# A change to a kernel

A Trainium2 kernel in raw Bass. Each change is traced through the code before it is run; then its result is given, and at the end why.

## The inputs

The reference program's inputs, by name, type and shape:

~~~text
L0_attn_q_x: float32 [8, 512, 256]
L0_attn_ln1_w: float32 [256]
L0_attn_ln1_b: float32 [256]
L0_attn_wq: float32 [256, 256]
L0_attn_bq: float32 [256]
L0_attn_wk: float32 [256, 256]
L0_attn_bk: float32 [256]
L0_attn_wv: float32 [256, 256]
L0_attn_bv: float32 [256]
L0_attn_wo: float32 [256, 256]
L0_attn_bo: float32 [256]
L0_attn_ln2_w: float32 [256]
L0_attn_ln2_b: float32 [256]
L0_attn_fc_w: float32 [256, 1024]
L0_attn_fc_b: float32 [1024]
L0_attn_proj_w: float32 [1024, 256]
L0_attn_proj_b: float32 [256]
L0_ffn_w_switch: float32 [256, 8]
L0_ffn_b_switch: float32 [8]
L0_ffn_w1: float32 [8, 256, 1024]
L0_ffn_b1: float32 [8, 1024]
L0_ffn_w2: float32 [8, 1024, 256]
L0_ffn_b2: float32 [8, 256]
~~~

## The kernel

This version passes the check below. Parts that the changes do not touch are left out, as marked.

~~~python
from collections import namedtuple
from contextlib import ExitStack
import concourse.bass as bass
from concourse import mybir
F32 = mybir.dt.float32
F32R = mybir.dt.float32r
BF16 = mybir.dt.bfloat16
I32 = mybir.dt.int32
ALU = mybir.AluOpType
ACT = mybir.ActivationFunctionType
AX = mybir.AxisListType.X
P = 128
# ... lines 13 to 20 left out
def build(nc, x_in, ln1_w, ln1_b, wq, bq, wk, bk, wv, bv, wo, bo, ln2_w, ln2_b,
          fc_w, fc_b, proj_w, proj_b, w_switch, b_switch, w1, b1, w2, b2, out):
    B, N, D = x_in.shape
# ... lines 24 to 26 left out
    KD = D // P
    HEADS = 16
    HD = D // HEADS
    HID = fc_w.shape[1]
    KM = HID // P
    E = b_switch.shape[0]
    CAP = int(CAP_FACTOR * T / E)
    SLOTS = E * CAP
    ST = CAP // P
    EH = w1.shape[2]
    KE = EH // P
# ... lines 38 to 41 left out
    BATCH = 4 * GROUP
# ... lines 43 to 46 left out
    table = nc.dram_tensor("table", [SLOTS, 2], F32).ap()
# ... lines 48 to 50 left out
    with ExitStack() as ctx:
        def sem(name):
            return ctx.enter_context(nc.semaphore(name))
        def sems(name, n):
            return [sem(f"{name}{i}") for i in range(n)]
        def tile(stack, name, shape, dt=F32):
            return stack.enter_context(nc.sbuf_tensor(name, shape, dt))
        def tiles(stack, name, n, shape, dt=F32):
            return [tile(stack, f"{name}{i}", shape, dt) for i in range(n)]
        def f32(ap):
            return ap.bitcast(F32)
        bank = [ctx.enter_context(nc.psum_tensor(f"bank{i}", [P, 512], F32)) for i in range(8)]
# ... lines 63 to 73 left out
        cols = tile(ctx, "cols", [P, col_rows])
        C_FCB = E * KE
        C_LN = C_FCB + KM
        BO, PB = 3 * D, 4 * D
        BIASES = 5 + E
        bias_rows = tile(ctx, "bias_rows", [P, BIASES * D], F32R)
        seen_sum = tile(ctx, "seen_sum", [P, 2, E], BF16)
        minus_half = tile(ctx, "minus_half", [P, GROUP])
        with ExitStack() as once:
            col_src = tile(once, "col_src", [col_rows, P])
            bias_raw = tile(once, "bias_raw", [BIASES, D])
# ... lines 85 to 89 left out
        down_w = tiles(ctx, "down_w", 2, [P, KM, D], F32R)
# ... lines 91 to 93 left out
        s_cols_src = sem("cols_src_loaded")
        s_bias_raw = sem("bias_raw_loaded")
# ... lines 96 to 101 stand in the diff
        s_mean, s_centred = sem("switch_mean"), sem("switch_centred")
# ... lines 103 to 111 left out
        s_piece = sems("piece_loaded", 4)
        s_whigh = sem("middle_high_made")
        s_wlow = sem("middle_low_made")
        s_bstat, s_broot, s_bturn, s_bfeat = sem("b_stats"), sem("b_roots"), sem("b_turned"), sem("b_features")
        s_blog, s_blge, s_blt = sem("b_logits"), sem("b_logits_out"), sem("b_logits_turned")
        s_bpick, s_bexp, s_bseen, s_bcount = sem("b_picked"), sem("b_exped"), sem("b_seen"), sem("b_counted")
        s_bdisp, s_bident, s_bfac, s_bmade = sem("b_dispatched"), sem("b_numbered"), sem("b_factors"), sem("b_passed")
# ... lines 119 to 129 left out
        def experts(stack, name, second, slots, source, target):
# ... lines 131 to 135 left out
            else:
                table = None
                slot = tile(stack, f"{n}_slot", [P, E * ST, 1], I32)[:]
                scale = tile(stack, f"{n}_scale", [P, E * ST, 1])[:]
# ... lines 140 to 151 left out
        with ExitStack() as phase:
            x_all = tile(phase, "x_all", [P, NT, D])
            tile(phase, "below_values", [P, 2, SETS, 32])
# ... lines 155 to 160 stand in the diff
            xt_a = [rows[:, s].rearrange("p (k t) -> p k t", k=KD) for rows in xa.buf.rows + xa.buf.unit[0:1]
                    for s in range(ST)]
            lgt_a = tiles(phase, "ra_lgt", 2, [P, P])
            stat_a = tile(phase, "ra_stat", [P, NT, 6])
            lg_a = tile(phase, "ra_lg", [P, NT, E])
            lgb_a = tile(phase, "ra_lgb", [P, NT, E])
            sub_a = tile(phase, "ra_sub", [P, NT, E])
# ... lines 168 to 172 left out
            PARTS, MARKS = 5, 6
# ... lines 174 to 184 left out
            id_i = tile(phase, "ra_id_i", [P, NT], I32)
        with ExitStack() as mid:
# ... lines 187 to 190 left out
            kvt = tile(mid, "kvt_", [P, 4, P])
# ... lines 192 to 198 stand in the diff
            z = tiles(mid, "z_", 5, [P, D])
# ... lines 200 to 203 left out
            ots = [tiles(mid, f"ots{i}_", 2, [P, D], F32R) for i in range(2)]
# ... lines 205 to 211 stand in the diff
            x2 = tile(mid, "x2_", [P, 2 * GROUP, D])
# ... lines 213 to 232 left out
        B_TURN, B_QK, B_V, B_ATT, B_KV, B_UP, B_DOWN = 0, 1, 2, 3, 4, 5, 6
# ... lines 234 to 236 left out
        s_znt, s_xnh, s_xnl = sem("zn_turned"), sem("xn_high"), sem("xn_low")
        s_qk, s_vv = sem("qk_projected"), sem("v_projected")
# ... lines 239 to 241 left out
        s_st1, s_kvt, s_kvturn, s_kv = sem("kv_t_summed"), sem("kv_t_copied"), sem("kv_turned"), sem("kv_copied")
        s_st2, s_att, s_ot = sem("att_summed"), sem("att_steps"), sem("o_turned")
        s_o, s_ol = sem("o_made"), sem("o_low")
        s_wo, s_xo, s_xr = sem("o_projected"), sem("xo_made"), sem("xr_made")
        s_hnt, s_hnh, s_hnl = sem("hn_turned"), sem("hn_high"), sem("hn_low")
        s_up, s_hid, s_hidl, s_down = sem("up_done"), sem("hid_made"), sem("hid_low"), sem("down_done")
# ... lines 248 to 252 left out
        def at(s, k):
            return s - k if 0 <= s - k < NT else None
# ... lines 255 to 259 left out
        def routed(s, after):
            found = [g for g in range(NG - 1) if logit_step(g) + after == s]
            return found[0] if found else None
# ... lines 263 to 277 left out
        pieces = [
# ... lines 279 to 281 left out
            (down_w, KM, [(proj_w, 0, D)]),
        ]
# ... lines 284 to 289 stand in the diff
            _, n, parts = pieces[i]
            return piece_raw[i % 2][:, 0:n * (parts[-1][1] + parts[-1][2])].rearrange("p (k n) -> p k n", k=n)
        def piece_cut(i, w, k, c, given):
            cut = w[:, k, c:c + D]
            if i == 0 and c == 0:
                return cut.rearrange("p (h d) -> p d h", h=HEADS) if given else cut.rearrange("p (d h) -> p d h", d=HD)
            return cut
        block = ctx.enter_context(nc.Block())
        @block.sync
        def _(sp):
# ... lines 300 to 334 left out
            for src, n in col_parts:
                sp.dma_start(col_src[row:row + n, :], src).then_inc(s_cols_src, 16)
                row += n
            for i, v in enumerate((bq, bk, bv, bo, proj_b)):
                sp.dma_start(bias_raw[i:i + 1, :], v.unsqueeze(0)).then_inc(s_bias_raw, 16)
            sp.dma_start(bias_raw[5:5 + E, :], b2).then_inc(s_bias_raw, 16)
            for c in range(PAIRS):
# ... lines 342 to 348 stand in the diff
                                     f32(part[:])).then_inc(s_bias_rows, 16)
                    for c in range(PAIRS):
                        load_weights(1, xa, c)
                store_quad(g)
            def read_table(ex):
# ... lines 354 to 359 stand in the diff
                    sp.dma_start(view[:, :, c:c + n], w.rearrange("(k p) n -> p k n", p=P)).then_inc(s_piece[i], 16)
            for u in range(E * PAIRS):
                x, j = divmod(u, PAIRS)
                if x + 2 < E:
                    load_weights(x + 2, xa, j)
# ... lines 365 to 368 left out
                elif LATE <= u < LATE + len(chunks):
# ... lines 370 to 375 stand in the diff
                sp.dma_start(x1[n % 8][:], mid_rows[n * P:(n + 1) * P, :]).then_inc(s_x[n % 8], 16)
# ... lines 377 to 395 left out
            def load_queries(n):
# ... lines 397 to 399 left out
                for t in range(8):
                    sp.dma_start(queries[i][t * HD:(t + 1) * HD, :, t * HEADS:(t + 1) * HEADS],
                                 qkv_rows[0, rows, :].rearrange(
                                     "(s t) (d h) -> t d s h", t=8, d=HD)[t]).then_inc(s_qin[i], 16)
# ... lines 404 to 408 left out
            for i in range(4):
# ... lines 410 to 415 stand in the diff
                if at(s, -2) is not None:
                    load_row(s + 2)
                if at(s, 2) is not None:
                    store_grids(s - 2)
                if at(s, 3) is not None:
# ... lines 421 to 449 left out
        def _(pool):
# ... lines 451 to 522 left out
            def run_experts(ex, between=None):
                load_rows(ex.first, ex)
                load_rows(ex.first + 1, ex)
                root_rows(ex.first, ex)
                load_rows(ex.first + 2, ex)
                for u in range(ex.first * PAIRS, ex.end * PAIRS + 2):
                    x, j = divmod(u, PAIRS)
                    if j == 0 and x + 1 < ex.end:
                        root_rows(x + 1, ex)
                    if u >= ex.first * PAIRS + 2:
                        px, pj = divmod(u - 2, PAIRS)
                        if pj == PAIRS - 1:
                            send_rows(px, ex)
                            if px + 3 < ex.end:
                                load_rows(px + 3, ex)
                            if between:
                                between(px)
# ... lines 540 to 580 left out
            def low_hidden(g, m):
# ... lines 582 to 585 left out
                pool.tensor_tensor(hids[1][u % 3][:], hid[u % 2][:], f32(hids[0][u % 3][:]),
                                   ALU.subtract).then_inc(s_hidl, 1)
            for i in range(4):
# ... lines 589 to 594 stand in the diff
                    low_hidden(g_up, 2 * j_up)
                if at(s, 5) is not None:
# ... lines 597 to 628 left out
        def _(act):
            def features(n, src):
                act.wait_ge(s_bturn, n + 1)
                if n >= GROUP:
                    act.wait_ge(s_blog, n // GROUP)
                act.copy(feat[n % GROUP][:], src[:, 0:D].rearrange("p (k t) -> p k t", k=KD)).then_inc(s_bfeat, 1)
            def logits_out_b(g, src):
                act.wait_ge(s_blog, g + 1)
                if g >= 1:
                    act.wait_ge(s_blt, g)
                act.copy(lgt_b[:], src[:, 0:P]).then_inc(s_blge, 1)
            def soften(g):
                act.wait_ge(s_bpick, 7 * g + 4)
                if g >= 2:
                    act.wait_ge(s_bdisp, 9 * (g - 2) + 2)
                act.activation(ex_b[g % 2][:], sub_b[g % 2][:], ACT.Exp).then_inc(s_bexp, 1)
# ... lines 645 to 672 left out
            def run_experts(ex, between=None):
                turn_rows(ex.first, ex)
                for u in range(ex.first * PAIRS, ex.end * PAIRS + 2):
                    x, j = divmod(u, PAIRS)
                    if x < ex.end:
                        relus(x, j, ex)
                        if j == 2 and x + 1 < ex.end:
                            turn_rows(x + 1, ex)
                    if x + 1 < ex.end:
                        high_weights(x + 1, ex, j)
                    if x < ex.end and between:
                        between(u)
# ... lines 685 to 717 left out
            act.copy(cols[:], bank[2][:, 0:col_rows]).then_inc(s_cols, 1)
# ... lines 719 to 722 left out
            def middle_weights(u):
# ... lines 724 to 759 stand in the diff
                if n >= 2:
                    act.wait_ge(s_grid[n % 2], 16 * (n // 2))
                act.activation(soft, bank[B_QK][:], ACT.Relu, scale=-1.0).then_inc(s_soft, 1)
                act.wait_ge(s_soft, 2 * n + 1)
                act.activation(soft, soft, ACT.Exp, scale=-1.0).then_inc(s_soft, 1)
                act.wait_ge(s_vv, n + 1)
                act.copy(feats[n % 2][:, 2 * D:3 * D], bank[B_V][:, 0:D]).then_inc(s_val, 1)
            def gelus(g, m):
# ... lines 768 to 773 stand in the diff
                if u >= 3:
                    act.wait_ge(s_down, u - 2)
                act.activation(hids[0][u % 3][:], bank[b][:], ACT.Gelu, bias=bias).then_inc(s_hid, 1)
# ... lines 777 to 788 stand in the diff
                    if n >= 1:
                        act.wait_ge(s_kvturn, n)
                    act.copy(kvt[:], bank[B_ATT][:].rearrange("p (i c) -> p i c", i=4)).then_inc(s_kvt, 1)
                if at(s, 5) is not None:
# ... lines 793 to 796 left out
                    act.copy(ots[0][n % 2][:], bank[B_KV][:, 0:D]).then_inc(s_o, 1)
                if routed(s, 1) is not None:
                    identify(routed(s, 1))
                if at(s, 2) is not None:
# ... lines 801 to 810 stand in the diff
                    turn_h(s - 6)
# ... lines 812 to 820 stand in the diff
            g = NG - 1
            for n in range(g * GROUP, NT):
                features(n, bank[(B_TURN, B_V, B_ATT, B_QK)[n % GROUP]])
            logits_out_b(g, bank[B_KV])
            soften(g)
# ... lines 826 to 835 left out
        def _(dve):
# ... lines 837 to 847 left out
            def choose(g, src):
                src = src[:, 0:P].rearrange("p (t e) -> p t e", t=GROUP)[:, :, 0:E]
                best, wide, step = best_b[g % 2], [P, GROUP, E], 7 * g
                dve.wait_ge(s_blt, g + 1)
                dve.wait_ge(s_broot, 2 * (g + 1))
                dve.tensor_tensor(lg_b[:], src, rstd_b[g % 2][:].unsqueeze(2).broadcast_to(wide), ALU.mult).then_inc(s_bpick, 1)
                dve.wait_ge(s_bpick, step + 1)
                dve.tensor_tensor(lg_b[:], lg_b[:], switch_all[:].unsqueeze(1).broadcast_to(wide), ALU.add).then_inc(s_bpick, 1)
                dve.wait_ge(s_bpick, step + 2)
                dve.tensor_reduce(best[:, 0], lg_b[:], AX, ALU.max).then_inc(s_bpick, 1)
                dve.wait_ge(s_bpick, step + 3)
                if g >= 2:
                    dve.wait_ge(s_bexp, g - 1)
                dve.tensor_tensor(sub_b[g % 2][:], lg_b[:], best[:, 0].unsqueeze(2).broadcast_to(wide), ALU.subtract).then_inc(s_bpick, 1)
                dve.wait_ge(s_bpick, step + 4)
                dve.scalar_tensor_tensor(out=mask_b[:], in0=sub_b[g % 2][:], scalar=0.0, in1=first_wins[:], op0=ALU.is_ge,
                                         op1=ALU.mult).then_inc(s_bpick, 1)
                dve.wait_ge(s_bpick, step + 5)
                dve.tensor_reduce(best[:, 1], mask_b[:], AX, ALU.max).then_inc(s_bpick, 1)
                dve.wait_ge(s_bpick, step + 6)
                dve.tensor_tensor(hot_b[g % 2][:], first_wins[:], best[:, 1].unsqueeze(2).broadcast_to(wide),
                                  ALU.is_equal).then_inc(s_bpick, 1)
            def count(g):
                if g + 1 < NG:
                    dve.wait_ge(s_bpick, 7 * (g + 1))
                    dve.wait_ge(s_bseen, 2 * g + 1)
                    dve.tensor_reduce(recent_b[:], hot_b[g % 2][:].rearrange("p t e -> p e t"), AX, ALU.add).then_inc(s_bseen, 1)
                    dve.wait_ge(s_bseen, 2 * g + 2)
                    if g >= 1:
                        dve.wait_ge(s_bcount, g)
                    dve.tensor_tensor(seen_sum[:, (g + 1) % 2], recent_b[:], seen_sum[:, g % 2], ALU.add).then_inc(s_bseen, 1)
            def read_counts(g, src):
                src = src[:, 0:GROUP * E].rearrange("p (t e) -> p t e", t=GROUP)
                dve.wait_ge(s_bcount, g + 1)
                dve.wait_ge(s_bpick, 7 * (g + 1))
                dve.tensor_tensor(cnt_b[:], src, hot_b[g % 2][:], ALU.mult).then_inc(s_bdisp, 1)
# ... lines 884 to 955 left out
            def run_experts(ex, between=None, meanwhile=None):
                if ex.slots is None:
                    dve.wait_ge(s_atab, 3)
                else:
                    dve.wait_ge(ex.sem.table, 16)
                dve.tensor_scalar(ex.buf.token[:], ex.buf.slot[:, :, 0], T - 1, None, ALU.min).then_inc(ex.sem.token, 1)
                if ex.slots is None:
                    dve.tensor_reduce(scale_a, found[:, :, 2:PARTS], AX, ALU.add).then_inc(s_atab, 1)
                    middle_biases()
                    dve.wait_ge(s_atab, 4)
                norm_rows(ex.first, ex, meanwhile)
                low_rows(ex.first, ex)
                for u in range(ex.first * PAIRS, ex.end * PAIRS + 2):
                    x, j = divmod(u, PAIRS)
                    if x < ex.end:
                        if j == 0 and x + 1 < ex.end:
                            norm_rows(x + 1, ex)
                        if j == 2 and x + 1 < ex.end:
                            low_rows(x + 1, ex)
                    if u >= ex.first * PAIRS + 2:
                        px, pj = divmod(u - 2, PAIRS)
                        if pj == PAIRS - 1:
                            finish(px, ex)
                    if x + 1 < ex.end:
                        low_weights(x + 1, ex, j)
                    if x < ex.end and between:
                        between(u)
# ... lines 983 to 1071 left out
            def middle_biases():
                high, low = bias_parts
                dve.wait_ge(s_bias_raw, 16 * 6)
                by_dim = bias_raw[0:1, :].rearrange("o (h d) -> o d h", h=HEADS)
                high_q, low_q = (part[0:1, :].rearrange("o (d h) -> o d h", d=HD) for part in bias_parts)
                dve.tensor_copy(high[:], bias_raw[:]).then_inc(s_bias_split, 1)
                dve.wait_ge(s_bias_split, 1)
                dve.tensor_tensor(low[:], bias_raw[:], f32(high[:]), ALU.subtract).then_inc(s_bias_split, 1)
                dve.wait_ge(s_bias_split, 2)
# ... lines 1081 to 1086 stand in the diff
                    dve.wait_ge(s_mean, 1)
                    dve.tensor_tensor(centred[:, :, 0:E], switch_w[:], bank[7][:, 0:E].unsqueeze(1).broadcast_to([P, KD, E]),
                                      ALU.subtract).then_inc(s_centred, 1)
# ... lines 1090 to 1109 left out
            dve.tensor_scalar(empty_a[:], number_a[:], 0.0, float(NOWHERE + 1), ALU.is_equal, ALU.mult).then_inc(s_atab, 1)
            dve.wait_ge(s_atab, 2)
            dve.scalar_tensor_tensor(out=slot_a, in0=number_a[:], scalar=-1.0, in1=empty_a[:], op0=ALU.add,
                                     op1=ALU.add).then_inc(s_atab, 1)
            def middle_weights(u):
                if LATE <= u < LATE + len(chunks):
# ... lines 1116 to 1123 stand in the diff
            run_experts(xa, middle_weights, while_rows_come)
            def low_o(n):
                dve.wait_ge(s_o, n + 1)
                dve.tensor_tensor(ots[1][n % 2][:], bank[B_KV][:, 0:D], f32(ots[0][n % 2][:]), ALU.subtract).then_inc(s_ol, 1)
            def attended(n):
# ... lines 1129 to 1132 left out
                dve.tensor_scalar(den[n % 2][:, 0], att[:, :, HD], ATTN_EPS, None, ALU.add).then_inc(s_att, 1)
# ... lines 1134 to 1137 left out
                    dve.wait_ge(s_ot, n - 1)
# ... lines 1139 to 1150 stand in the diff
                dve.bn_aggr(st[:, 6:8], st[:, 0:6]).then_inc(stat, 1)
            def add_rest(g):
                for t in range(GROUP):
                    n = g * GROUP + t
                    if t == 0:
                        dve.wait_ge(s_down, (g + 1) * KM)
                    dve.wait_ge(s_xr, n + 1)
                    if n >= 2 * GROUP:
                        dve.wait_ge(s_bmade, n - 2 * GROUP + 1)
                        dve.wait_ge(s_bturn, n - 2 * GROUP + 1)
# ... lines 1161 to 1174 stand in the diff
                    dve.tensor_scalar(z[n1 % 5][:], x1[n1 % 8][:], st[:, 6:7], st[:, 8:9], ALU.subtract,
# ... lines 1176 to 1188 stand in the diff
                    dve.scalar_tensor_tensor(out=soft, in0=bank[B_QK][:], scalar=0.0, in1=soft,
                                             op0=ALU.max, op1=ALU.add).then_inc(s_feat, 1)
# ... lines 1191 to 1210 left out
                if n5 is not None:
                    st = sth[n5 % 3]
                    dve.wait_ge(s_rsh, 2 * (n5 + 1))
                    if n5 >= 1:
# ... lines 1215 to 1228 stand in the diff
                for half in range(2):
# ... lines 1230 to 1250 left out
        def _(pe):
            def mm(dst, left, right, start=False, stop=False):
                return pe.matmul(dst, left, right, start=start, stop=stop, skip_group_check=True)
# ... lines 1254 to 1262 left out
            def turned(n, dst):
                pe.wait_ge(s_x2, n + 1)
                for k in range(KD):
                    last = turn(dst[:, k * P:(k + 1) * P], x2[:, n % (2 * GROUP), k * P:(k + 1) * P])
                last.then_inc(s_bturn, 1)
            def logits(g, dst):
                pe.wait_ge(s_bfeat, (g + 1) * GROUP)
                for k in range(KD):
                    for i in range(GROUP):
                        last = mm(dst[32 * i:32 * i + 32, 0:P], centred[:, k], feat[i][:, k], k == 0, k == KD - 1)
                last.then_inc(s_blog, 1)
# ... lines 1274 to 1276 left out
            def count(g, dst):
                dst = dst[:, 0:GROUP * E].rearrange("p (t e) -> p t e", t=GROUP)
                hot = hot_b[g % 2]
                pe.wait_ge(s_bpick, 7 * (g + 1))
                mm(dst, upto[:], hot[:], start=True)
                for j in range(GROUP - 1):
                    mm(dst[:, j + 1:], ones_bf[:], hot[:, j:j + 1].broadcast_to([P, GROUP - 1 - j, E]))
                pe.wait_ge(s_bseen, 2 * g + 1)
                mm(dst, ones_bf[:], seen_sum[:, g % 2:g % 2 + 1].broadcast_to([P, GROUP, E]), stop=True).then_inc(s_bcount, 1)
# ... lines 1286 to 1311 left out
            def down(x, j, ex):
# ... lines 1313 to 1315 left out
                if j == 0:
# ... lines 1317 to 1322 left out
                    for s in range(ST):
                        add_bias(dst[:, s * D:(s + 1) * D], bias_rows[:, (5 + x - ex.first) * D:(6 + x - ex.first) * D], s == 0)
                pe.wait_ge(ex.sem.relu, 2 * (u + 1))
                pe.wait_ge(ex.sem.got2[j], 16 * (x + 1))
                for i in range(2):
                    m = 2 * j + i
# ... lines 1329 to 1335 stand in the diff
                    if x < ex.end:
                        up(x, j, ex)
                        if j == 2 and x + 1 < ex.end:
                            turn_rows(x + 1, ex)
# ... lines 1340 to 1345 stand in the diff
                if n >= 3:
                    pe.wait_ge(s_axt, n - 2)
                for k in range(KD):
                    last = turn(bank[n % 3][:, k * P:(k + 1) * P], x_all[:, n, k * P:(k + 1) * P])
                last.then_inc(s_aturn, 1)
            def logits_a(g):
# ... lines 1352 to 1356 left out
                for k in range(KD):
                    for i in range(GROUP):
                        last = mm(bank[4][32 * i:32 * i + 32, 0:P], centred[:, k], xt_a[(g * GROUP + i) % 8][:, k],
# ... lines 1360 to 1384 left out
            for g in range(NG + 2):
# ... lines 1386 to 1388 left out
                if g == 0:
# ... lines 1390 to 1392 left out
                    for k in range(KD):
                        last = mm(bank[7][:, 0:E], mean_mat[:], switch_w[:, k], k == 0, k == KD - 1)
# ... lines 1395 to 1403 left out
                      start=True, stop=True).then_inc(s_cols_t, 1)
# ... lines 1405 to 1411 stand in the diff
                    pe.wait_ge(s_att, 4 * n - 3)
                for i in range(4):
                    for j in range(4):
                        last = mm(bank[B_ATT][32 * j:32 * j + 32, i * P:(i + 1) * P], values[n % 2][:, set_of(i, j)],
                                  keys[n % 2][:, set_of(i, j)], True, True)
# ... lines 1417 to 1424 stand in the diff
            def sum_att(n):
                pe.wait_ge(s_kv, n + 1)
                pe.wait_ge(s_qin[n % 2], 16 * 8 * (n // 2 + 1))
                for i in range(4):
                    for j in range(4):
                        last = mm(bank[B_ATT][32 * j:32 * j + 32, i * P:(i + 1) * P], kv[:, i, 32 * j:32 * j + 32],
                                  queries[n % 2][:, set_of(i, j)], True, True)
                last.then_inc(s_st2, 1)
            def turn_o(n):
                pe.wait_ge(s_att, 4 * (n + 1))
                for k in range(KD):
                    last = turn(bank[B_KV][:, k * P:(k + 1) * P], on[n % 2][:, k * P:(k + 1) * P])
                last.then_inc(s_ot, 1)
            def up_mid(g, m):
# ... lines 1439 to 1444 stand in the diff
                    pe.wait_ge(s_hid, 2 * (u - 1))
                elif u >= 1:
                    pe.wait_ge(s_hid, 2 * u)
                for k in range(KD):
                    last = product(bank[b][:], (up_w[0][:, k, m * P:(m + 1) * P], up_w[1][:, k, m * P:(m + 1) * P]),
                                   (hnts[0][g % 2][:, k], hnts[1][g % 2][:, k]), k == 0, k == KD - 1)
                last.then_inc(s_up, 1)
            def down_mid(g, m):
# ... lines 1453 to 1455 left out
                for t in range(GROUP):
# ... lines 1457 to 1461 left out
                    last = product(dst, (hids[0][u % 3][:, t * P:(t + 1) * P], hids[1][u % 3][:, t * P:(t + 1) * P]),
                                   (down_w[0][:, m], down_w[1][:, m]), False, m == KM - 1)
                last.then_inc(s_down, 1)
            def project(n):
# ... lines 1466 to 1468 left out
                for k in range(KD):
                    last = product(dst, (ots[0][n % 2][:, k * P:(k + 1) * P], ots[1][n % 2][:, k * P:(k + 1) * P]),
                                   (o_w[0][:, k], o_w[1][:, k]), False, k == KD - 1)
                last.then_inc(s_wo, 1)
            def qkv(n, v_free):
                hi, lo = xnts[0][n % 2], xnts[1][n % 2]
                pe.wait_ge(s_xnl, n + 1)
                for b, c0, w, done in ((B_QK, 0, 2 * D, s_qk), (B_V, 2 * D, D, s_vv)):
# ... lines 1477 to 1479 left out
                    if b == B_V and v_free:
                        pe.wait_ge(*v_free)
                    add_bias(dst, bias_rows[:, c0:c0 + w], True)
                    for k in range(KD):
                        last = product(dst, (hi[:, k], lo[:, k]),
                                       (qkv_w[0][:, k, c0:c0 + w], qkv_w[1][:, k, c0:c0 + w]), False, k == KD - 1)
# ... lines 1486 to 1494 stand in the diff
                n = at(s, 2)
                if n is not None:
                    dst = bank[B_TURN]
                    pe.wait_ge(s_zn, n + 1)
                    if turn_free:
                        pe.wait_ge(*turn_free)
# ... lines 1501 to 1525 stand in the diff
                    turn_free = (s_bfeat, n + 1)
                if at(s, 5) is not None:
                    pe.wait_ge(*v_free)
                    project(s - 5)
                    v_free = (s_xo, s - 4)
                n = at(s, 6)
                if n is not None:
                    dst = bank[B_TURN]
                    pe.wait_ge(s_hn, n + 1)
                    if turn_free:
                        pe.wait_ge(*turn_free)
# ... lines 1537 to 1543 stand in the diff
                if g is not None:
                    pe.wait_ge(*v_free)
                    turn_logits_b(g, bank[B_V])
                    v_free = (s_bpick, 7 * g + 1)
# ... lines 1548 to 1566 stand in the diff
                turned(n, bank[(B_TURN, B_V, B_ATT, B_QK)[n % GROUP]])
            logits(g, bank[B_KV])
            turn_logits_b(g, bank[B_UP])
            count(g, bank[B_KV])
            pe.wait_ge(s_bdisp, 9 * NG)
            run_experts(xb)
# ... lines 1573 to 1594 left out
~~~

## The check

Each version is built for the chip and then run in the instruction-level simulator with its race detector on. The run must end, and the outputs must be finite and agree with the reference within bounds. A version can fail by a data race, a semaphore race, a deadlock, NaN or inf, wrong values, a read of memory that it has not written, or a refusal by the build. The simulator fills memory that was never written with NaN and refuses most reads of bytes that still belong to an earlier tile. The race detector takes semaphore waits and drains, with what follows from them, as order. Queue order serves between TensorE's matmuls and transposes, except in the row-tile case below; on another engine it does not order a compute instruction's write after an earlier compute instruction's read, whatever the distance. It also counts as data races, when nothing orders them, two engines on one PSUM bank and 32-partition quadrant, reads included; two matmuls from different row tiles of one tiling mode into one bank and quadrant; and two Pool instructions in which different Q7 cores both read or both write the same 16 partitions, the cores being counted from each operand's start partition. A wait on an engine's compute instruction covers its earlier compute instructions. Most reads of SBUF or PSUM bytes last written under another tensor's name are refused, padding included.

## Change 1, to the kernel above

~~~diff
--- before.py
+++ after.py
@@ -96,6 +96,7 @@
         s_cols_t = sem("cols_turned")
         s_cols = sem("cols_made")
         s_bias_split = sem("bias_split")
+        s_foldq, s_folded, s_fcb = sem("ln1_b_spread"), sem("ln_biases_folded"), sem("hidden_bias_made")
         s_bias_rows = sem("bias_rows_made")
         s_blank = sem("tables_blanked")
         s_x = sems("x_loaded", GROUP + NG - 1)
@@ -155,6 +156,9 @@
             xa = experts(phase, "a", 0, None, x_rows, mid_rows)
             small_a = tile(phase, "ra_small", [P, 9, NT])
             mv_a = tile(phase, "ra_mv", [P, NT, 2])
+            fold_q = tile(phase, "fold_q", [P, 3, KD, 3])
+            bias_q = tile(phase, "bias_q", [3, D])
+            bias_q_parts = tiles(phase, "bias_q_part", 2, [3, D], F32R)
             rstd_a = tile(phase, "ra_rstd", [P, NT])
             with ExitStack() as inner:
                 piece_raw = tiles(inner, "piece_raw", 2, [P, KM * D])
@@ -192,7 +196,6 @@
             kv = tile(mid, "kv_", [P, 4, P])
             att = tile(mid, "att_", [P, HEADS, 32])
             den = tiles(mid, "den_", 2, [P, 2, HEADS])
-            xnt = tile(mid, "xnt_", [P, KD, P])
             xnts = [tiles(mid, f"xnts{i}_", 2, [P, KD, P], F32R) for i in range(2)]
             scrap = tile(mid, "scrap", [P, 1])
             x1 = tiles(mid, "x1_", 8, [P, D])
@@ -205,7 +208,6 @@
             xo = tiles(mid, "xo_", 3, [P, D])
             xr = tiles(mid, "xr_", 9, [P, D])
             hn = tile(mid, "hn_", [P, D])
-            hnt = tile(mid, "hnt_", [P, KD, P])
             hnts = [tiles(mid, f"hnts{i}_", 2, [P, KD, GT], F32R) for i in range(2)]
             hid = tiles(mid, "hid_", 2, [P, GT])
             hids = [tiles(mid, f"hids{i}_", 3, [P, GT], F32R) for i in range(2)]
@@ -284,6 +286,10 @@
         chunks = [(i, k, c) for i, (_, n, parts) in enumerate(pieces) for k in range(n)
                   for c in range(0, parts[-1][1] + parts[-1][2], D)]
         LATE = 4
+        LN_OF = {0: 0, 2: 2}
+        def ln_column(i, k):
+            return cols[:, C_LN + i * KD + k:C_LN + i * KD + k + 1]
+        FOLD = 5
         def chunks_through(i):
             return sum(c[0] <= i for c in chunks)
         def piece_view(i):
@@ -342,7 +348,7 @@
                 load_weights(0, xa, c)
             for g in range(NG):
                 if g == NG - 2:
-                    sp.wait_ge(s_bias_split, 4)
+                    sp.wait_ge(s_bias_split, 5)
                     sp.wait_ge(s_pool_const, 12)
                     for i, part in enumerate(bias_parts):
                         sp.dma_start(f32(bias_rows[i:i + 1, :]).rearrange("o (b d) -> o b d", b=BIASES),
@@ -354,6 +360,8 @@
                 sp.dma_start(ex.buf.table[:], ex.slots.rearrange("(c p) r -> p c r", p=P)).then_inc(ex.sem.table, 16)
             def load_piece(i):
                 view = piece_view(i)
+                if i == 2:
+                    sp.wait_ge(s_folded, 1)
                 for w, c, n in pieces[i][2]:
                     if i >= 2:
                         sp.wait_ge(s_wlow, chunks_through(i - 2))
@@ -370,6 +378,11 @@
                     i = chunks[u - LATE][0]
                     if i + 2 < len(pieces) and chunks[u - LATE + 1][0] != i:
                         load_piece(i + 2)
+                if u == FOLD + 4:
+                    sp.wait_ge(s_bias_split, 10)
+                    for i, part in enumerate(bias_q_parts):
+                        sp.dma_start(f32(bias_rows[i:i + 1, 0:3 * D]).rearrange("o (b d) -> o b d", b=3),
+                                     f32(part[:])).then_inc(s_bias_rows, 16)
             def load_row(n):
                 if n >= 8:
                     sp.wait_ge(s_xr, n - 7)
@@ -410,6 +423,7 @@
                 sp.wait_ge(xa.sem.sent[i], 16 * (E * ST // 4))
             sp.wait_ge(xa.sem.down, E * PAIRS)
             sp.wait_ge(s_wlow, len(chunks))
+            sp.wait_ge(s_folded, 2)
             for n in range(2):
                 load_row(n)
             for s in range(MID_STEPS):
@@ -589,6 +603,7 @@
                 pool.wait_ge(xa.sem.sent[i], 16 * (E * ST // 4))
             pool.wait_ge(xa.sem.down, E * PAIRS)
             pool.wait_ge(s_wlow, len(chunks))
+            pool.wait_ge(s_folded, 2)
             for s in range(MID_STEPS):
                 g_up, j_up = divmod(s - 10, GROUP)
                 if 0 <= g_up < NG:
@@ -724,36 +739,24 @@
                 if LATE <= u < LATE + len(chunks):
                     i, k, c = chunks[u - LATE]
                     act.wait_ge(s_piece[i], 16 * len(pieces[i][2]))
-                    act.copy(piece_cut(i, pieces[i][0][0], k, c, False),
-                             piece_cut(i, piece_view(i), k, c, True)).then_inc(s_whigh, 1)
+                    high, given = piece_cut(i, pieces[i][0][0], k, c, False), piece_cut(i, piece_view(i), k, c, True)
+                    if i in LN_OF:
+                        act.activation(high, given, ACT.Identity, scale=ln_column(LN_OF[i], k)).then_inc(s_whigh, 1)
+                    else:
+                        act.copy(high, given).then_inc(s_whigh, 1)
             run_experts(xa, middle_weights)
             def turn_zn(n):
-                src = bank[B_TURN]
-                for k in range(KD):
-                    w, b = (cols[:, C_LN + i * KD + k:C_LN + i * KD + k + 1] for i in (0, 1))
-                    if k == 0:
-                        act.wait_ge(s_znt, n + 1)
-                    if k == 0 and n >= 1:
-                        act.wait_ge(s_xnl, n)
-                    act.activation(xnt[:, k], src[:, k * P:(k + 1) * P], ACT.Identity, bias=b, scale=w).then_inc(s_xnh, 1)
-                    if k == 0 and n >= 2:
-                        act.wait_ge(s_vv, n - 1)
-                    act.activation(xnts[0][n % 2][:, k], src[:, k * P:(k + 1) * P], ACT.Identity, bias=b,
-                                   scale=w).then_inc(s_xnh, 1)
+                act.wait_ge(s_znt, n + 1)
+                if n >= 2:
+                    act.wait_ge(s_vv, n - 1)
+                act.copy(xnts[0][n % 2][:], bank[B_TURN][:, 0:D].rearrange("p (k t) -> p k t", k=KD)).then_inc(s_xnh, 1)
             def turn_h(n):
                 g, t = divmod(n, GROUP)
-                src = bank[B_TURN]
-                for k in range(KD):
-                    w, b = (cols[:, C_LN + i * KD + k:C_LN + i * KD + k + 1] for i in (2, 3))
-                    if k == 0:
-                        act.wait_ge(s_hnt, n + 1)
-                    if k == 0 and n >= 1:
-                        act.wait_ge(s_hnl, n)
-                    act.activation(hnt[:, k], src[:, k * P:(k + 1) * P], ACT.Identity, bias=b, scale=w).then_inc(s_hnh, 1)
-                    if k == t == 0 and g >= 2:
-                        act.wait_ge(s_up, (g - 1) * KM)
-                    act.activation(hnts[0][g % 2][:, k, t * P:(t + 1) * P], src[:, k * P:(k + 1) * P], ACT.Identity,
-                                   bias=b, scale=w).then_inc(s_hnh, 1)
+                act.wait_ge(s_hnt, n + 1)
+                if t == 0 and g >= 2:
+                    act.wait_ge(s_up, (g - 1) * KM)
+                act.copy(hnts[0][g % 2][:, :, t * P:(t + 1) * P],
+                         bank[B_TURN][:, 0:D].rearrange("p (k t) -> p k t", k=KD)).then_inc(s_hnh, 1)
             def qkv(n):
                 soft = feats[n % 2][:, 0:2 * D]
                 act.wait_ge(s_qk, n + 1)
@@ -768,6 +771,8 @@
                 b, u = B_QK if g == STAGED and m % 2 else B_UP, g * KM + m
                 bias = cols[:, C_FCB + m:C_FCB + m + 1]
                 act.wait_ge(s_up, u + 1)
+                if u == 0:
+                    act.wait_ge(s_fcb, 1)
                 if u >= 2:
                     act.wait_ge(s_hidl, u - 1)
                 act.activation(hid[u % 2][:], bank[b][:], ACT.Gelu, bias=bias).then_inc(s_hid, 1)
@@ -777,12 +782,15 @@
             for i in range(4):
                 act.wait_ge(xa.sem.sent[i], 16 * (E * ST // 4))
             act.wait_ge(s_wlow, len(chunks))
+            act.wait_ge(s_folded, 2)
             for s in range(MID_STEPS):
                 if at(s, 2) is not None:
                     turn_zn(s - 2)
                 g_up, j_up = divmod(s - 10, GROUP)
                 if 0 <= g_up < NG:
                     gelus(g_up, 2 * j_up)
+                if routed(s, 0) is not None:
+                    logits_out_b(routed(s, 0), bank[B_V])
                 if at(s, 4) is not None:
                     n = s - 4
                     act.wait_ge(s_st1, n + 1)
@@ -801,10 +809,10 @@
                     if s - 2 >= 1:
                         act.wait_ge(s_exp, s - 2)
                     act.activation(scrap[:], minus_half[:, 0:1], ACT.Exp).then_inc(s_exp, 1)
-                if routed(s, 2) is not None:
-                    soften(routed(s, 2))
                 if at(s, 2) is not None:
                     qkv(s - 2)
+                if routed(s, 1) is not None:
+                    soften(routed(s, 1))
                 for n in turned_at(s, 0):
                     features(n, bank[B_TURN])
                 if at(s, 6) is not None:
@@ -812,9 +820,7 @@
                 if 0 <= g_up < NG:
                     gelus(g_up, 2 * j_up + 1)
                 for n in turned_at(s, 1):
-                    features(n, bank[B_TURN])
-                if routed(s, 0) is not None:
-                    logits_out_b(routed(s, 0), bank[B_V])
+                    features(n, bank[B_KV])
                 if 0 <= s - ATTENTION_OVER - 2 < PAIRS:
                     act.wait_ge(s_st2, NT)
                     high_weights(E, xb, s - ATTENTION_OVER - 2)
@@ -1081,6 +1087,7 @@
                 dve.tensor_copy(high_q, by_dim).then_inc(s_bias_split, 1)
                 dve.wait_ge(s_bias_split, 3)
                 dve.tensor_tensor(low_q, by_dim, f32(high_q), ALU.subtract).then_inc(s_bias_split, 1)
+                dve.tensor_copy(bias_q[:], bias_raw[0:3, :]).then_inc(s_bias_split, 1)
             for g in range(NG):
                 stats_a(g)
                 if g == 0:
@@ -1116,8 +1123,32 @@
                     i, k, c = chunks[u - LATE]
                     view, (high, low) = piece_view(i), pieces[i][0]
                     dve.wait_ge(s_whigh, u - LATE + 1)
-                    dve.tensor_tensor(piece_cut(i, low, k, c, False), piece_cut(i, view, k, c, True),
-                                      f32(piece_cut(i, high, k, c, False)), ALU.subtract).then_inc(s_wlow, 1)
+                    high, low = (piece_cut(i, w, k, c, False) for w in (high, low))
+                    if i in LN_OF:
+                        dve.scalar_tensor_tensor(out=low, in0=piece_cut(i, view, k, c, True), scalar=ln_column(LN_OF[i], k),
+                                                 in1=f32(high), op0=ALU.mult, op1=ALU.subtract).then_inc(s_wlow, 1)
+                    else:
+                        dve.tensor_tensor(low, piece_cut(i, view, k, c, True), f32(high), ALU.subtract).then_inc(s_wlow, 1)
+                if u == 0:
+                    dve.memset(fold_q[:], 0.0).then_inc(s_foldq, 1)
+                    dve.wait_ge(s_foldq, 1)
+                    dve.wait_ge(s_cols, 1)
+                    for i in range(3):
+                        dve.tensor_copy(fold_q[:, i, :, i], cols[:, C_LN + KD:C_LN + 2 * KD]).then_inc(s_foldq, 1)
+                if u == FOLD + 2:
+                    by_dim = bias_q[0:1, :].rearrange("o (h d) -> o d h", h=HEADS)
+                    high, low = bias_q_parts
+                    high_q, low_q = (part[0:1, :].rearrange("o (d h) -> o d h", d=HD) for part in bias_q_parts)
+                    dve.wait_ge(s_folded, 1)
+                    dve.tensor_tensor(bias_q[:], bank[5][0:3, 0:D], bias_q[:], ALU.add).then_inc(s_bias_split, 1)
+                    dve.wait_ge(s_bias_split, 6)
+                    dve.tensor_copy(high[:], bias_q[:]).then_inc(s_bias_split, 1)
+                    dve.wait_ge(s_bias_split, 7)
+                    dve.tensor_tensor(low[:], bias_q[:], f32(high[:]), ALU.subtract).then_inc(s_bias_split, 1)
+                    dve.wait_ge(s_bias_split, 8)
+                    dve.tensor_copy(high_q, by_dim).then_inc(s_bias_split, 1)
+                    dve.wait_ge(s_bias_split, 9)
+                    dve.tensor_tensor(low_q, by_dim, f32(high_q), ALU.subtract).then_inc(s_bias_split, 1)
             def while_rows_come(a, b):
                 for c in range(a, b):
                     low_weights(0, xa, c)
@@ -1139,12 +1170,14 @@
                 dve.tensor_tensor(on[n % 2][:].rearrange("p (h e) -> p h e", e=HD), att[:, :, 0:HD],
                                   den[n % 2][:, 1].unsqueeze(2).broadcast_to([P, HEADS, HD]), ALU.mult).then_inc(s_att, 1)
             def low_zn(n):
-                dve.wait_ge(s_xnh, 4 * (n + 1))
-                dve.tensor_tensor(xnts[1][n % 2][:], xnt[:], f32(xnts[0][n % 2][:]), ALU.subtract).then_inc(s_xnl, 1)
+                dve.wait_ge(s_xnh, n + 1)
+                dve.tensor_tensor(xnts[1][n % 2][:], bank[B_TURN][:, 0:D].rearrange("p (k t) -> p k t", k=KD),
+                                  f32(xnts[0][n % 2][:]), ALU.subtract).then_inc(s_xnl, 1)
             def low_h(n):
                 g, t = divmod(n, GROUP)
-                dve.wait_ge(s_hnh, 4 * (n + 1))
-                dve.tensor_tensor(hnts[1][g % 2][:, :, t * P:(t + 1) * P], hnt[:],
+                dve.wait_ge(s_hnh, n + 1)
+                dve.tensor_tensor(hnts[1][g % 2][:, :, t * P:(t + 1) * P],
+                                  bank[B_TURN][:, 0:D].rearrange("p (k t) -> p k t", k=KD),
                                   f32(hnts[0][g % 2][:, :, t * P:(t + 1) * P]), ALU.subtract).then_inc(s_hnl, 1)
             def aggregate(st, stat, n):
                 dve.wait_ge(stat, 2 * n + 1)
@@ -1161,14 +1194,20 @@
                         dve.wait_ge(s_x2s[g % 2], 16 * (g // 2))
                     dve.tensor_tensor(x2[:, n % (2 * GROUP)], bank[B_DOWN + t // 2][:, (t % 2) * D:(t % 2 + 1) * D],
                                       xr[n % 9][:], ALU.add).then_inc(s_x2, 1)
+            dve.wait_ge(s_folded, 2)
             for i in range(4):
                 dve.wait_ge(xa.sem.sent[i], 16 * (E * ST // 4))
             dve.wait_ge(xa.sem.down, E * PAIRS)
             dve.memset(seen_sum[:, 0], 0.0).then_inc(s_bseen, 1)
             for s in range(MID_STEPS):
                 n1, n2, n4, n5 = (at(s, k) for k in (1, 2, 4, 5))
+                if s == 5:
+                    dve.tensor_tensor(cols[:, C_FCB:C_FCB + KM], bank[B_DOWN][:, 0:KM], cols[:, C_FCB:C_FCB + KM],
+                                      ALU.add).then_inc(s_fcb, 1)
                 if n2 is not None:
                     low_zn(n2)
+                if routed(s, 2) is not None:
+                    read_counts(routed(s, 2), bank[B_KV])
                 if n1 is not None:
                     st = stz[n1 % 3]
                     dve.wait_ge(s_rsz, 3 * (n1 + 1))
@@ -1176,13 +1215,13 @@
                                       ALU.mult).then_inc(s_z, 1)
                 if n5 is not None:
                     low_o(n5)
-                if routed(s, 2) is not None:
-                    read_counts(routed(s, 2), bank[B_V])
                 if n1 is not None:
                     if n1 >= 1:
                         dve.wait_ge(s_znt, n1)
                     dve.tensor_scalar(zn[:], x1[n1 % 8][:], st[:, 6:7], st[:, 9:10], ALU.subtract,
                                       ALU.mult).then_inc(s_zn, 1)
+                if routed(s, 1) is not None:
+                    choose(routed(s, 1), bank[B_V])
                 if n2 is not None:
                     dve.wait_ge(s_soft, 2 * (n2 + 1))
                     soft = feats[n2 % 2][:, 0:2 * D]
@@ -1215,14 +1254,13 @@
                         dve.wait_ge(s_hnt, n5)
                     dve.tensor_scalar(hn[:], xo[n5 % 3][:], st[:, 6:7], st[:, 8:9], ALU.subtract,
                                       ALU.mult).then_inc(s_hn, 1)
+                if at(s, 6) is not None:
+                    low_h(s - 6)
                 if n4 is not None:
                     attended(n4)
-                if at(s, 6) is not None:
-                    low_h(s - 6)
                 if routed(s, 2) is not None:
                     dispatch(routed(s, 2))
                 if routed(s, 1) is not None:
-                    choose(routed(s, 1), bank[B_V])
                     count(routed(s, 1))
                 for n in passed_at(s):
                     passed(n)
@@ -1329,7 +1367,7 @@
                     for s in range(ST):
                         last = mm(dst[:, s * D:(s + 1) * D], h[:, i, s * P:(s + 1) * P], w[:, m], stop=m == KE - 1)
                 last.then_inc(ex.sem.down, 1)
-            def run_experts(ex):
+            def run_experts(ex, between=None):
                 turn_rows(ex.first, ex)
                 for u in range(ex.first * PAIRS, ex.end * PAIRS + 2):
                     x, j = divmod(u, PAIRS)
@@ -1340,6 +1378,8 @@
                     if u >= ex.first * PAIRS + 2:
                         px, pj = divmod(u - 2, PAIRS)
                         down(px, pj, ex)
+                    if between:
+                        between(u)
             def turn_x(n):
                 g = n // GROUP
                 pe.wait_ge(*((s_x[n], 16) if g == 0 else (s_x[GROUP + g - 1], 16)))
@@ -1405,7 +1445,22 @@
             slot_tokens(0)
             count_a(1)
             slot_tokens(1)
-            run_experts(xa)
+            def fold_ln1(u):
+                if u == FOLD:
+                    pe.wait_ge(s_foldq, 4)
+                    pe.wait_ge(s_piece[0], 16 * 3)
+                    for i in range(3):
+                        for k in range(KD):
+                            last = mm(bank[5][0:3, 0:D], fold_q[:, i, k], piece_view(0)[:, k, i * D:(i + 1) * D],
+                                      i == k == 0, i == 2 and k == KD - 1)
+                    last.then_inc(s_folded, 1)
+            run_experts(xa, fold_ln1)
+            pe.wait_ge(s_piece[2], 16)
+            for m in range(KM):
+                for k in range(KD):
+                    last = mm(bank[B_DOWN][:, m:m + 1], piece_view(2)[:, k, m * P:(m + 1) * P], ln_column(3, k),
+                              m == k == 0, m == KM - 1 and k == KD - 1)
+            last.then_inc(s_folded, 1)
             def sum_kv(n):
                 pe.wait_ge(s_kvin[n % 2], 16 * 9 * (n // 2 + 1))
                 if n >= 1:
@@ -1417,8 +1472,6 @@
                 last.then_inc(s_st1, 1)
             def turn_kv(n):
                 pe.wait_ge(s_kvt, n + 1)
-                if n >= 1:
-                    pe.wait_ge(s_ol, n)
                 for i in range(4):
                     last = turn(bank[B_KV][:, i * P:(i + 1) * P], kvt[:, i])
                 last.then_inc(s_kvturn, 1)
@@ -1439,6 +1492,8 @@
                 b, u = B_QK if g == STAGED and m % 2 else B_UP, g * KM + m
                 if m == 0:
                     pe.wait_ge(s_hnl, (g + 1) * GROUP)
+                if u == 0:
+                    pe.wait_ge(s_fcb, 1)
                 if b == B_QK and m == 1:
                     pe.wait_ge(s_feat, NT)
                 elif b == B_QK or g == STAGED and m >= 2:
@@ -1486,9 +1541,11 @@
                     last.then_inc(done, 1)
             for i in range(4):
                 pe.wait_ge(xa.sem.sent[i], 16 * (E * ST // 4))
+            pe.wait_ge(s_bias_rows, 64)
             pe.wait_ge(s_wlow, len(chunks))
             turn_free = None
             v_free = None
+            kv_free = None
             for s in range(MID_STEPS):
                 g_up, j_up = divmod(s - 10, GROUP)
                 g_down, j_down = divmod(s - 11, GROUP)
@@ -1501,25 +1558,30 @@
                     for k in range(KD):
                         last = turn(dst[:, k * P:(k + 1) * P], zn[:, k * P:(k + 1) * P])
                     last.then_inc(s_znt, 1)
-                    turn_free = (s_xnh, 4 * (n + 1))
+                    turn_free = (s_xnl, n + 1)
                 if 0 <= g_up < NG:
                     up_mid(g_up, 2 * j_up)
+                g = routed(s, 0)
+                if g is not None:
+                    pe.wait_ge(*v_free)
+                    logits(g, bank[B_V])
+                    v_free = (s_blge, g + 1)
                 if at(s, 4) is not None:
                     sum_kv(s - 4)
                 if at(s, 5) is not None:
+                    pe.wait_ge(*kv_free)
                     turn_o(s - 5)
-                g = routed(s, 2)
-                if g is not None:
-                    pe.wait_ge(*v_free)
-                    count(g, bank[B_V])
-                    v_free = (s_bdisp, 9 * g + 1)
+                    kv_free = (s_ol, s - 4)
                 if at(s, 2) is not None:
                     qkv(s - 2, v_free)
                     v_free = (s_val, s - 1)
                 if 0 <= g_down < NG:
                     down_mid(g_down, 2 * j_down + 1)
                 if at(s, 4) is not None:
+                    if kv_free:
+                        pe.wait_ge(*kv_free)
                     turn_kv(s - 4)
+                    kv_free = (s_kv, s - 3)
                 for n in turned_at(s, 0):
                     pe.wait_ge(*turn_free)
                     turned(n, bank[B_TURN])
@@ -1537,7 +1599,7 @@
                     for k in range(KD):
                         last = turn(dst[:, k * P:(k + 1) * P], hn[:, k * P:(k + 1) * P])
                     last.then_inc(s_hnt, 1)
-                    turn_free = (s_hnh, 4 * (n + 1))
+                    turn_free = (s_hnl, n + 1)
                 if 0 <= g_up < NG:
                     up_mid(g_up, 2 * j_up + 1)
                 g = routed(s, 1)
@@ -1548,19 +1610,20 @@
                 if at(s, 4) is not None:
                     sum_att(s - 4)
                 for n in turned_at(s, 1):
-                    pe.wait_ge(*turn_free)
-                    turned(n, bank[B_TURN])
-                    turn_free = (s_bfeat, n + 1)
-                g = routed(s, 0)
+                    pe.wait_ge(*kv_free)
+                    turned(n, bank[B_KV])
+                    kv_free = (s_bfeat, n + 1)
+                g = routed(s, 1)
                 if g is not None:
-                    pe.wait_ge(*v_free)
-                    logits(g, bank[B_V])
-                    v_free = (s_blge, g + 1)
+                    pe.wait_ge(*kv_free)
+                    count(g, bank[B_KV])
+                    kv_free = (s_bdisp, 9 * g + 1)
                 if 0 <= g_up < NG:
                     down_mid(g_up, 2 * j_up)
             g = NG - 1
             pe.wait_ge(*turn_free)
             pe.wait_ge(*v_free)
+            pe.wait_ge(*kv_free)
             pe.wait_ge(s_att, 4 * NT)
             pe.wait_ge(s_hid, 2 * NG * KM)
             for n in range(g * GROUP, NT):
~~~

### Trace

1. The hunks, in the diff's order.
- New semaphores `s_foldq`, `s_folded`, `s_fcb`.
- New phase tiles `fold_q`, `bias_q`, `bias_q_part0/1`; `xnt_` and `hnt_` are removed.
- Helpers `LN_OF`, `ln_column`, `FOLD = 5`.
- SP: `s_bias_split` 4 becomes 5, `load_piece(2)` waits on `s_folded`, and two more DMAs go into `bias_rows[:, 0:3D]` at u = 9.
- SP, Pool, ACT and DVE each wait for `s_folded` 2 before the middle.
- ACT: weights are scaled, plain copies out of `B_TURN`, `s_fcb` wait, `logits_out_b` and `soften` moved, second `features` from `B_KV`.
- DVE: `bias_q` work, scaled low weights, `cols` update at s = 5, `low_zn`/`low_h` read PSUM, `read_counts`, `choose` and `low_h` moved.
- PE: fold products in banks 5 and 6, `s_bias_rows` 64, `kv_free`, logits earlier, count at `routed(s, 1)`.

2. Shapes. `queries[i][t * HD:(t + 1) * HD]` over 8 values of t gives HD = 16, so D = 256 and KD = 2. `fold_q[:, i, k]` is [128, 3], and the moving cut is [128, 256], so the output `bank[5][0:3, 0:D]` is 1 KiB of one 2 KiB bank. Only column i of `fold_q[:, i]` is nonzero, so row i collects its own projection and adds zeros for the others. One start at `i == k == 0` suits one accumulation group.

3. Is `fold_q` ready? DVE runs the memset, waits for `s_foldq` 1, waits `s_cols` 1, then makes three disjoint copies, reaching 4. PE waits 4. `cols` is thereby ordered for PE as well. Piece 0 is awaited with `16 * 3`.

4. Could piece 0 be overwritten under PE? `load_piece(2)` reuses `piece_raw[0]`, and `if i == 2: sp.wait_ge(s_folded, 1)` holds it.

5. The bias chain. `middle_biases` brings `s_bias_split` to 5 with `bias_q`'s copy; the add makes 6, then 7, 8, 9, 10, each but the first preceded by its own wait. Does the add read `bias_q` safely? The copy precedes the `s_foldq` increments on DVE, PE waits for those, and DVE waits for `s_folded`: an ordered chain. The add takes only one PSUM input, `bank[5]`.

6. Is SP stuck at u = 9? It needs DVE u = 7, which needs PE u = 5, working on experts 0 and 1. Their weights are issued by then, as `load_weights(x + 2, ...)` shows. No cycle appears. SP's earlier wait for 5 needs just one DVE copy more than 4.

7. The second DMA pair rewrites columns 0 to 3D that the first pair wrote. PE's `down` adds bias from `bias_rows` at u = 2, before the fold at u = 5; its wait on the first pair would order them, but lines 1317 to 1322 are left out. Expert biases start at column 5D, disjoint from the rewrite. PE then waits for 64 before the middle `qkv`.

8. `bias_q_part` lies in phase memory that `mid` reuses, and only PE waits for 64. Tiles written behind a PE middle step are ordered. Early writes (`x1`, the LN1 statistics) do not wait for 64 themselves; whether another wait orders them behind that DMA read is not followed here, and a clash needs an address overlap that cannot be formed from the printed allocations. `fold_q` and the piece 2 data are guarded by `s_folded` 2 on the four other engines.

9. The second fold writes `bank[B_DOWN]`, bank 6, right after `run_experts(xa, fold_ln1)`, with only `pe.wait_ge(s_piece[2], 16)`. The `sent` waits come later. If the experts' last accumulators sat in bank 6, DVE's `finish` could still be reading them. The lines naming those banks (1313 to 1315) are left out, so this stays open. The group itself is sound: one start clears the bank's bits, each other column overwrites at k = 0 and adds at k = 1, as the Trainium skill's page on PSUM states. It also makes any two engines on one bank and quadrant at once a collision, so this bank's owner matters.

10. `s_fcb`: DVE reads bank 6 at s = 5 after `s_folded` 2, and up starts at s = 10 with `if u == 0: pe.wait_ge(s_fcb, 1)`. Down follows up, so bank 6 is not overwritten early. ACT waits too before its first bias read.

11. Removed waits. `turn_zn` drops `s_xnl`. For n = 2, ACT waits `s_vv` 1; PE reached that after `s_xnl` 1, so DVE's read of `xnts[0][0]` is done. DVE's rewrite of `xnts[1][0]` follows `s_xnh` 3, which ACT gave after that wait. `turn_h` is covered the same way by `s_up`. Bank 0: ACT copies, DVE waits `s_xnh` and reads, PE waits `s_xnl`; no two engines overlap.

12. `kv_free`. At s = 4, `turn_kv(0)` sets `(s_kv, 1)`. At s = 5, `turn_o(0)` waits for it and sets `(s_ol, 1)`, then `turn_kv(1)` waits for that; `low_o(0)` gives it that step. After `count(g)` the next user waits `s_bdisp` 9g + 1, which the early `read_counts` gives before `low_o`.

13. `choose` now stands before `feats`, `hn` and `low_h` on DVE. PE reaches `turn_logits_b` in that step needing `low_zn`, `low_o` and the previous step's `hn`, all issued earlier on DVE. ACT's `soften` waits for `choose` and stands before `features(n, bank[B_TURN])`. If a step had both `turned_at(s, 0)` and `routed(s, 1)`, PE's `turn_free` wait would close a cycle. Whether they share a step is decided in unprinted lines.

14. `logits(g, bank[B_V])` moved from behind `turned_at(s, 1)` to before both turns. It waits `s_bfeat` `(g + 1) * GROUP`. If a row of group g were turned in that same step, PE would wait on its own later transposes. `logit_step` and `turned_at` are left out and unchanged, so the overlap cannot be established.

15. Scaled weights: ACT rounds `w * scale` to `high`, and DVE forms `view * column - high`, which keeps the split. Pieces 0 and 2 use columns 0 and 2, as the old LN code did. The deleted bias goes into the folds; both fold sums are algebraically right.

16. Weighing. No printed line closes a fault. The riskiest new accesses are the bank 6 fold, whose clash depends on unseen expert banks, and the earlier logits, whose order depends on an unseen step table. The closed chains (`s_folded`, `s_bias_split` 10, `s_bias_rows` 64, `s_xnl`, `kv_free`) hold. The narrow forecast is a pass, with deadlock and a bank race as the remaining risks.

Verdict before the run: it passes the check (chance of passing: 52 in 100).

### Result

The version deadlocked.

~~~text
DeadlockException: Deadlock detected!
simulate(): machine quiescent with 8 timeline(s) still parked — deadlock:
  Core 0: DVE waits for PE, PE waits for DVE.
  Core 0: DVE is stuck at I-5314 (EventSemaphore, just before kernel.py:859): b_logits_turned (Sem157) is 0 and must be >= 1. PE I-9524 (Matmult, kernel.py:1300) would add 1, but comes 1 instruction after I-9523, where PE is stuck; 7 more instructions would add to it.
  Core 0: PE is stuck at I-9523 (EventSemaphore, just before kernel.py:1300): xo_made (Sem235) is 13 and must be >= 14. DVE I-5335 (TensorTensor, kernel.py:1240) would add 1, but comes 12 instructions after I-5314, where DVE is stuck; 18 more instructions would add to it.
  Core 0: PL is stuck at I-1665 (TensorScalarPtr, kernel.py:592): h_stats (Sem206) is 26 and must be >= 28. DVE I-5337 (BNStats, kernel.py:1242) would add 1, but comes 13 instructions after I-5314, where DVE is stuck; 37 more instructions would add to it.
  Core 0: ACT is stuck at I-3222 (Activation, kernel.py:659): b_picked (Sem158) is 0 and must be >= 4. DVE I-5315 (TensorTensor, kernel.py:859) would add 1, but comes 1 instruction after I-5314, where DVE is stuck; 55 more instructions would add to it.
  Core 0: SP is stuck at I-628 (EventSemaphore, just before kernel.py:394): feat_made (Sem216) is 16 and must be >= 17. DVE I-5329 (TensorScalarPtr, kernel.py:1228) would add 1, but comes 8 instructions after I-5314, where DVE is stuck; 15 more instructions would add to it.
~~~

## Trying a fix

DVE is parked in `choose(0)` for `b_logits_turned` 1. PE, due to give it at 1300, waits there for `xo_made` 14. In that step `project(s - 5)` fills `bank[B_V]` and sets `v_free = (s_xo, s - 4)`, so s is 18; `turn_logits_b` takes the bank next and needs that release. Its DVE instruction, at 1240, stands 12 behind I-5314. The change moved `choose` ahead of it. ACT, Pool and SP wait for later DVE instructions. With PE's order kept, `choose` must follow `xo_made`. Back directly before `count`, it stands behind `low_h`, which needs ACT's `turn_h`; the moved `soften` stands before `turn_h` and needs `b_picked` 4 from `choose`. So `soften` returns to `routed(s, 2)` as well. Stopping between the two would leave the likely later Pool roots for `s_broot` and ACT's second `gelus` in question.

~~~diff
--- before.py
+++ after.py
@@ -810,8 +810,8 @@
                         act.wait_ge(s_exp, s - 2)
                     act.activation(scrap[:], minus_half[:, 0:1], ACT.Exp).then_inc(s_exp, 1)
+                if routed(s, 2) is not None:
+                    soften(routed(s, 2))
                 if at(s, 2) is not None:
                     qkv(s - 2)
-                if routed(s, 1) is not None:
-                    soften(routed(s, 1))
                 for n in turned_at(s, 0):
                     features(n, bank[B_TURN])
@@ -1221,6 +1221,4 @@
                     dve.tensor_scalar(zn[:], x1[n1 % 8][:], st[:, 6:7], st[:, 9:10], ALU.subtract,
                                       ALU.mult).then_inc(s_zn, 1)
-                if routed(s, 1) is not None:
-                    choose(routed(s, 1), bank[B_V])
                 if n2 is not None:
                     dve.wait_ge(s_soft, 2 * (n2 + 1))
@@ -1262,4 +1260,5 @@
                     dispatch(routed(s, 2))
                 if routed(s, 1) is not None:
+                    choose(routed(s, 1), bank[B_V])
                     count(routed(s, 1))
                 for n in passed_at(s):
~~~

`xo_made` 14 now comes before `choose(0)`, and ACT reaches `turn_h` without waiting for it. PE's `count` stands at the end of the step and receives `b_picked` from `choose`; `soften` one step later still precedes `dispatch`. Both calls regain their places from the passing kernel, and no count or tile changes. The remaining risk is a fault that the deadlock hid: the bank 6 fold, reused phase memory, or the last steps with `kv_free`. A pass is more likely than not. Chance of passing: 72 in 100.

The patched version passed the check.

The run confirms the cause: with `choose` behind the residual rows and `soften` a step later, the check passes (not run on a chip). This cures the cycle. It gives up two of the change's moves, the earlier `choose` and `soften`. The doubts about the Pool roots and the second `gelus` rest on left-out lines. A place directly before the printed `st = sth[n5 % 3]` block, with `soften` kept, is untried.

## Why change 1 failed

Two in-order queues close a cycle when each waits for an instruction that stands later in the other; the rule follows from the code. Before the change `choose` stood directly before DVE's `count(routed(s, 1))`, behind the residual rows, so the release of `bank[B_V]` came first. The Trainium skill's page on debugging hangs lists an unsatisfiable set of semaphore waits as a cause, so a chip would hang too (not run).

The trace in hindsight. Step 13 went wrong. It said that PE reaches `turn_logits_b` "needing `low_zn`, `low_o` and the previous step's `hn`, all issued earlier on DVE". It never opened the `v_free` that PE waits for there, and step 12 followed only `kv_free`.

The printed text held most of the answer. Nothing resets `v_free = (s_xo, s - 4)` before `pe.wait_ge(*v_free)` under `g = routed(s, 1)`. On DVE, everything printed from the loop's start to the new `choose` is the `cols` add, `low_zn`, `read_counts`, `z`, `low_o` and `zn`; none increments `s_xo`. The line that does is left out, and only the message shows where it stands.

The doubts in steps 8, 9 and 14 concern lines that the patched version keeps, and it passed the check with them; so they were not faults for the checker. The possible cycle through `soften` and `turn_free` in step 13 was not the one reported, and the patch takes `soften` out of it. Step 16 did name deadlock as a remaining risk, but not from this place.

To carry over. When a consumer is moved earlier in one engine's loop step, resolve every wait in front of its producer on the other engine, a variable one such as `v_free` included, to its semaphore and value in that same step. Then check that no such increment comes from an instruction behind the moved wait, either on the consumer's engine or on an engine that itself waits for one there.
